# A change to a kernel

A Trainium2 kernel in raw Bass. Each change is traced through the code before it is run; then its result is given, and at the end why.

## The inputs

From the reference program:

~~~python
kernel_name = 'mk_flamingo_gated_d1_seqx_r4_4e4fe0'
~~~

The reference program's inputs, by name, type and shape:

~~~text
x: float32 [2, 1024, 256]
ctx_768: float32 [2, 64, 192]
g_xattn: float32 [1]
g_ffn: float32 [1]
L0_xattn_g_x: float32 [256]
L0_xattn_b_x: float32 [256]
L0_xattn_g_c: float32 [192]
L0_xattn_b_c: float32 [192]
L0_xattn_Wq: float32 [256, 1024]
L0_xattn_Wk: float32 [192, 1024]
L0_xattn_Wv: float32 [192, 1024]
L0_xattn_Wo: float32 [1024, 256]
L0_ffn_router_w: float32 [256, 8]
L0_ffn_router_b: float32 [8]
L0_ffn_w1: float32 [8, 256, 512]
L0_ffn_b1: float32 [8, 512]
L0_ffn_w2: float32 [8, 512, 256]
L0_ffn_b2: float32 [8, 256]
L0_ffn_sw1: float32 [2, 256, 512]
L0_ffn_sb1: float32 [2, 512]
L0_ffn_sw2: float32 [2, 512, 256]
L0_ffn_sb2: float32 [2, 256]
~~~

## The kernel

This version passes the check below. Parts that the changes do not touch are left out, as marked.

~~~python
import numpy as np
import concourse.bass as bass
from concourse import mybir
from contextlib import ExitStack
F32 = mybir.dt.float32
F32R = mybir.dt.float32r
I32 = mybir.dt.int32
U32 = mybir.dt.uint32
ALU = mybir.AluOpType
ACT = mybir.ActivationFunctionType
AX = mybir.AxisListType
P = 128
BATCH, SEQ, D = 2, 1024, 256
TOK = BATCH * SEQ
NT = TOK // P
TPB = SEQ // P
KD = D // P
H, DH, CTX, CDIM = 16, 64, 64, 192
NPAIR = H // 2
HJ = H * CTX
KC, CK = 2, CDIM // 2
E, S, HID = 8, 2, 512
HC = HID // P
SHC = S * HC
TOPK = 2
SLOT_TILES = TOK * TOPK // P + E - 1
SLOTS = SLOT_TILES * P
SUB = 256
TPS = SUB // P
NSUB = TOK // SUB
EARLY = 6
PAIRS = SHC // 2
BANK = 512
INNER = H * DH
EPS = 1e-5
SCALE = 1.0 / np.sqrt(DH)
# ... lines 37 to 44 stand in the diff
          router_w, router_b, w1, b1, w2, b2, sw1, sb1, sw2, sb2, out):
    st = ExitStack()
    with st:
        def sb(name, shape, dt=F32):
            return st.enter_context(nc.sbuf_tensor(name, shape, dt))
        def sem(name):
# ... lines 51 to 63 stand in the diff
        AT_W2 = AT_STEP + 2 * SUB * 2 + 2 * HT_WORDS
        END = AT_W2 + W_WORDS
# ... lines 66 to 70 left out
        def at_words(name, shape, word, dt=F32):
            return nc.alloc_sbuf_tensor_at(name, shape, dt, offset=origin + 4 * word)
# ... lines 73 to 79 stand in the diff
        VW = split("VW", [P, BATCH, NPAIR, D], AT_W + 2 * A_WORDS, AT_W + 3 * A_WORDS)
        w1_raw = at_words("w1_raw", [P, E, KD, HID], AT_W)
        w1_s = split("w1", [P, E, KD, HID], AT_W + W_WORDS, AT_W)
        w2_raw = at_words("w2_raw", [P, E, HC, D], AT_W2)
        w2_s = split("w2", [P, E, HC, D], AT_W2_HI, AT_W2)
# ... lines 85 to 92 left out
        def row_of(word, specs):
            got = []
# ... lines 95 to 99 left out
        (ctx_sb, cn, cnT, kbd, wqT), end = row_of(AT_W + 2 * A_WORDS, [
            ("ctx_sb", [P, CDIM], F32), ("cn", [P, CDIM], F32), ("cnT", [P, KC, P], F32),
            ("kbd", [P, NPAIR, BATCH, P], F32), ("wqT", [P, NPAIR, KD, P], F32)])
        assert end <= AT_W + 4 * A_WORDS
        (Eb0, Eb1, half_sum, zbuf, xn_raw, xn_hi, xn_lo, pt_hi, pt_lo, ybuf, yTb, vbd), scratch = row_of(AT_STEP, [
# ... lines 105 to 107 left out
            ("ybuf", [P, 2, D], F32), ("yTb", [P, 2, KD, P], F32), ("vbd", [P, NPAIR, BATCH, P], F32)])
# ... lines 109 to 118 stand in the diff
             ("iota_e_i", [P, E], I32), ("iota_tile_i", [P, NT], I32), ("iota_slot_i", [P, SLOT_TILES], I32),
             ("iota_e", [P, E], F32), ("iota_tile", [P, NT], F32), ("iota_slot", [P, SLOT_TILES], F32),
# ... lines 121 to 134 left out
        def shared_buffers(name, cols_at, stage_at):
            return (split(name + "_cols", [P, TPS, KD, P], cols_at, cols_at + KD * SUB),
                    at_words(name + "_stage", [P, 2, 2, SUB], stage_at),
# ... lines 138 to 150 stand in the diff
        gx_col, bx_col = (vec_col[:, SHC + i * KD:SHC + (i + 1) * KD] for i in range(2))
        gc_col, bc_col = (cvec_col[:, i * KC:(i + 1) * KC] for i in range(2))
# ... lines 153 to 158 left out
        tg = sb("tg", [P, 2])
        half_tg = sb("half_tg", [P, 1])
        minus_half = sb("minus_half", [P, NT])
        eps_col, warm = sb("eps_col", [P, 1]), sb("warm", [P, 1])
        stc, mvc, vec, rc = sb("stc", [P, 6]), sb("mvc", [P, 2]), sb("vec", [P, 1]), sb("rc", [P, 1])
# ... lines 164 to 172 stand in the diff
        ld_ctx, ld_cvec, ld_k, ld_v, ld_o, ld_small, ld_gate, ld_b2 = (
            sem(n) for n in ("ld_ctx", "ld_cvec", "ld_k", "ld_v", "ld_o", "ld_small", "ld_gate", "ld_b2"))
        NX, NQ = 4, 2
# ... lines 176 to 183 stand in the diff
        kv_zeroed, cvec_psum, cvec_ready, vec_psum, vec_ready, kv_psum, kv_ready, wqt_psum, wqt_ready = (
            sem(n) for n in ("kv_zeroed", "cvec_psum", "cvec_ready", "vec_psum", "vec_ready", "kv_psum", "kv_ready",
                             "wqt_psum", "wqt_ready"))
        fold_psum, fold_hi, fold_lo, vw_psum, vw_hi, vw_lo = (
            sem(n) for n in ("fold_psum", "fold_hi", "fold_lo", "vw_psum", "vw_hi", "vw_lo"))
        st1_ready, mv1_ready, r1_step, r1_ready, tg_ready, htg_ready = (
            sem(n) for n in ("st1_ready", "mv1_ready", "r1_step", "r1_ready", "tg_ready", "htg_ready"))
        z_ready, zt_psum, xn_raw_ready, xn_hi_ready, xn_ready, s_psum, max_ready, sub_ready, exp_ready = (
            sem(n) for n in ("z_ready", "zt_psum", "xn_raw_ready", "xn_hi_ready", "xn_ready", "s_psum", "max_ready",
                             "sub_ready", "exp_ready"))
# ... lines 194 to 201 stand in the diff
            sem(n) for n in ("sw_hi_ready", "sw_ready", "w1_hi_ready", "w1_ready", "w2_hi_ready", "w2_dve", "w2_pool"))
        route, chosen_ready, count_psum, dif_ready, ex_ready, pos_ready, routed_all = (
            sem(n) for n in ("route", "chosen_ready", "count_psum", "dif_ready", "ex_ready", "pos_ready", "routed_all"))
        cols_hi, cols_ready, comb_ready, ct_psum, bias_hi, cur_ready, sh_psum, sh_raw, sh_hi, sh_lo, acc_psum, acc_free = (
# ... lines 206 to 223 stand in the diff
        def peeled(t):
# ... lines 225 to 235 left out
        def attention(eng, step, before={}):
# ... lines 237 to 243 left out
            for i in range(LOOP1, STEPS.stop):
                if i in before:
                    before[i]()
                step(i, i % 2, lambda t: 0 <= t < NT, i)
# ... lines 248 to 259 stand in the diff
        def turn_of(c):
            return c - len(LATER)
# ... lines 262 to 266 left out
        def experts(eng):
# ... lines 268 to 271 left out
        def routed(eng, step, before={}):
            for s in range(ROUTED0):
                if s in before:
                    before[s]()
                step(s, s % 2, s)
            with eng.Fori(0, (ROUTED1 - ROUTED0) // UNROLL) as j:
                for u in range(UNROLL):
                    step(j * UNROLL + (u + ROUTED0), (u + ROUTED0) % 2, u + ROUTED0)
# ... lines 280 to 287 stand in the diff
        def _(sp):
# ... lines 289 to 292 left out
            sp.dma_start(wk_sb[0:CK], Wk.rearrange("(k p) n -> p k n", p=CK)).then_inc(ld_k, 16)
            n = NT // NX
            sp.dma_start(xs_all[:, 0:n, :], x_rows[:, 0:n, :]).then_inc(ld_x[0], 16)
            sp.dma_start(wv_sb[0:CK], Wv.rearrange("(k p) n -> p k n", p=CK)).then_inc(ld_v, 16)
            for i in range(1, NX):
                sp.dma_start(xs_all[:, i * n:(i + 1) * n, :], x_rows[:, i * n:(i + 1) * n, :]).then_inc(ld_x[i], 16)
# ... lines 299 to 307 left out
            sp.wait_ge(rows_zeroed, 1)
            for n in range(COPIES):
# ... lines 310 to 351 stand in the diff
            nc.gpsimd.memset(eps_col[:, :], EPS).then_inc(consts_a, 1)
            nc.gpsimd.memset(ones[:, :], 1.0).then_inc(consts_a, 1)
            pool.wait_ge(consts_a, 3)
            nc.gpsimd.affine_select(out=ident[:, :], in_=ones[:, :], compare_op=ALU.is_equal, fill=0.0, base=0,
                                    pattern=[[-1, P]], channel_multiplier=1).then_inc(consts, 1)
            nc.gpsimd.affine_select(out=before[:, :], in_=ones[:, :], compare_op=ALU.is_gt, fill=0.0, base=0,
                                    pattern=[[1, P]], channel_multiplier=-1).then_inc(consts, 1)
            nc.gpsimd.memset(kbd[:, :, :, :], 0.0).then_inc(kv_zeroed, 1)
            pool.wait_ge(cmv_ready, 1)
            nc.gpsimd.tensor_scalar(vec[:, :], mvc[:, 1:2], EPS, None, ALU.add).then_inc(cve_ready, 1)
            pool.wait_ge(cve_ready, 1)
            nc.gpsimd.tensor_tensor(rc[:, :], vec[:, :], minus_half[:, 0:1], ALU.pow).then_inc(crc_ready, 1)
            nc.gpsimd.memset(vbd[:, :, :, :], 0.0).then_inc(kv_zeroed, 1)
# ... lines 365 to 379 stand in the diff
                nc.gpsimd.tensor_tensor(ra[:, g], ve1[:, g], minus_half[:, g], ALU.pow).then_inc(r1_step, 1)
                pool.wait_ge(r1_step, n + 2)
                nc.gpsimd.tensor_tensor(rq[:, g], ra[:, g], ra[:, g], ALU.mult).then_inc(r1_step, 1)
                pool.wait_ge(r1_step, n + 3)
                nc.gpsimd.tensor_tensor(rq[:, g], rq[:, g], mv1[:, g, 1], ALU.mult).then_inc(r1_step, 1)
                pool.wait_ge(r1_step, n + 4)
                nc.gpsimd.tensor_scalar(rq[:, g], rq[:, g], EPS, None, ALU.add).then_inc(r1_step, 1)
                pool.wait_ge(r1_step, n + 5)
                nc.gpsimd.tensor_tensor(rb[:, g], rq[:, g], minus_half[:, g], ALU.pow).then_inc(r1_step, 1)
# ... lines 389 to 397 stand in the diff
                q = 1 - par
# ... lines 399 to 429 left out
            def columns_rest(c):
                pool.wait_ge(cols_hi, c + 1)
                nc.gpsimd.tensor_tensor(cols_l[:, :, :, :], yT[:, c * TPS:(c + 1) * TPS, :, :],
                                        cols_h[:, :, :, :].bitcast(F32), ALU.subtract).then_inc(cols_ready, 1)
            attention(pool, step, {-1: lambda: twice(1), NT - 2: beside_last})
            for c in LATER:
                for j in range(PAIRS):
                    pool.wait_ge(sh_hi, c * PAIRS + j + 1)
                    pair = slice(2 * j, 2 * j + 2)
                    nc.gpsimd.tensor_tensor(hT_l[:, pair, :], stage[:, j % 2, :, :], hT_h[:, pair, :].bitcast(F32),
# ... lines 440 to 464 stand in the diff
                act.dma_start(cvec_rows[n * KC:(n + 1) * KC, :], v.rearrange("(k p) -> k p", p=CK)).then_inc(ld_cvec, 16)
            act.wait_ge(consts_a, 1)
            nc.scalar.activation(warm[:, :], minus_half[:, 0:1], ACT.Exp)
            at_row = 0
            for v, n in ((sb1.rearrange("s (m p) -> (s m) p", p=P), SHC), (g_x.rearrange("(k p) -> k p", p=P), KD),
                         (b_x.rearrange("(k p) -> k p", p=P), KD), (b1.rearrange("e (m p) -> (e m) p", p=P), E * HC)):
                act.dma_start(vec_rows[at_row:at_row + n, :], v).then_inc(ld_small, 16)
# ... lines 472 to 511 left out
            def step(i, par, has, fixed):
# ... lines 513 to 544 left out
                if has(i - 1):
# ... lines 546 to 548 left out
                    src = bank[7][:, 0:D].rearrange("p (k n) -> p k n", k=KD)
# ... lines 550 to 557 stand in the diff
                    nc.scalar.activation(sw_s[0][:, piece], sw_raw[:, piece], ACT.Copy).then_inc(sw_hi_ready, 1)
# ... lines 559 to 565 stand in the diff
                    if not (peeled(c) and c * PAIRS + j < 2):
                        act.wait_ge(sh_lo, c * PAIRS + (j - 1))
                    for u in range(2):
                        last = nc.scalar.activation(stage[:, j % 2, u, :], bank[2 + j][:, u * SUB:(u + 1) * SUB], ACT.Gelu,
                                                    bias=sb1_col[:, 2 * j + u:2 * j + u + 1])
# ... lines 571 to 576 stand in the diff
                act.wait_ge(yt_ready, TPS)
                columns(0, early)
# ... lines 579 to 583 left out
            columns(1, early)
# ... lines 585 to 625 stand in the diff
                else:
# ... lines 627 to 633 stand in the diff
                    act.wait_ge(ht_lo, s)
# ... lines 635 to 637 left out
                last.then_inc(ht_raw, 1)
# ... lines 639 to 650 stand in the diff
                shared(c, late)
        @block.tensor
        def _(pe):
            pe.wait_ge(consts, 2)
# ... lines 655 to 720 left out
            def step(i, par, has, fixed):
# ... lines 722 to 768 left out
                def output(parts, start, stop):
                    b = i // TPB
                    n = 0
                    for p_part, v_part in parts:
                        for c in range(NPAIR):
                            last = nc.tensor.matmul(bank[1][:, 0:D], p_part[:, c, :],
                                                    v_part[:, at(b), c, :].rearrange("p b n -> p (b n)"),
                                                    start=start and n == 0, stop=stop and n == NPAIR - 1)
                            n += 1
                    return last
# ... lines 779 to 894 left out
            def step(s, par, u):
# ... lines 896 to 921 left out
            expert, fetch = experts(pe)
# ... lines 923 to 937 left out
        def _(dve):
# ... lines 939 to 978 left out
            def values_rest(pieces):
                for n in pieces:
# ... lines 981 to 983 left out
                    nc.vector.tensor_tensor(VW[1][:, b, c:c + 2, :], bank[VW_BANKS[n]].rearrange("p (c n) -> p c n", c=2),
                                            VW[0][:, b, c:c + 2, :].bitcast(F32), ALU.subtract).then_inc(vw_lo, 1)
            def small_things():
                dve.wait_ge(ld_b2, (2 + 2 * COPIES) * 16)
                nc.vector.tensor_copy(bias_rows[:, :], b2_rows[:, :]).then_inc(b2_hi, 1)
                dve.wait_ge(b2_hi, 1)
                r = slice(2 * GAP, 3 * GAP)
# ... lines 991 to 997 stand in the diff
            def alone():
                dve.wait_ge(consts, 2)
            def step(i, par, has, fixed):
                q = 1 - par
                if has(i - 1):
                    dve.wait_ge(o_psum, i)
                    row = xs_all[:, at(i - 1), :].rearrange("p a d -> p (a d)")
                    nc.vector.scalar_tensor_tensor(row, bank[1][:, 0:D], tg[:, 0:1], row, ALU.mult, ALU.add
                                                   ).then_inc(x1_ready, 1)
# ... lines 1007 to 1031 left out
                if has(i + 1):
                    alone()
                    dve.wait_ge(half_ready, i + 2)
                    nc.vector.tensor_reduce(sm[:, q, :], half_sum[:, :, :], AX.X, ALU.add).then_inc(sum_ready, 1)
# ... lines 1036 to 1039 left out
                    dve.wait_ge(tg_ready, 1)
                if has(i - 1):
# ... lines 1042 to 1048 stand in the diff
                if has(i + 2):
                    alone()
                    dve.wait_ge(s_psum, i + 3)
                    scores = psum[:, (2 + 2 * par) * BANK:(4 + 2 * par) * BANK].rearrange("p (h j) -> p h j", h=H)
                    nc.vector.tensor_reduce(mx[:, par, :], scores, AX.X, ALU.max).then_inc(max_ready, 1)
                if has(i - 2):
# ... lines 1055 to 1057 left out
                    nc.vector.tensor_tensor(lg[:, par, :], bank[0][:, 0:E], rb_bc[:, :], ALU.add).then_inc(l_ready, 1)
# ... lines 1059 to 1073 left out
            def columns_rest(c, buffers):
                cols_h, cols_l = buffers[0]
                dve.wait_ge(cols_hi, c + 1)
                nc.vector.tensor_tensor(cols_l[:, :, :, :], yT[:, bass.ds(c * TPS, TPS), :, :],
                                        cols_h[:, :, :, :].bitcast(F32), ALU.subtract).then_inc(cols_ready, 1)
# ... lines 1079 to 1084 left out
            def bias_weights(c, with_later=False):
                for n, b in enumerate((c, c - DELAY) if with_later else (c,)):
                    last = nc.vector.tensor_copy(
                        comb_cur[:, n, :, :].rearrange("p t (n e) -> p t n e", n=COPIES)[:, :, :, 0:BIAS_ROWS],
                        comb[:, bass.ds(b * TPS, TPS), :].unsqueeze(2).broadcast_to([P, TPS, COPIES, BIAS_ROWS]))
                last.then_inc(comb_ready, 1)
# ... lines 1091 to 1119 left out
            nc.vector.tensor_tensor(chosen[:, :, :], oh[:, 0, :, :], oh[:, 1, :, :], ALU.add).then_inc(chosen_ready, 1)
# ... lines 1121 to 1125 left out
            link(nc.vector.tensor_tensor(prob[:, 1, :], ex[:, :], prob[:, 0, :], ALU.mult))
            for k in range(TOPK):
# ... lines 1128 to 1134 stand in the diff
            for t in range(TPS):
# ... lines 1136 to 1165 left out
            nc.vector.tensor_copy(pos[:, :, :], pos_f[:, :, :]).then_inc(pos_ready, 1)
# ... lines 1167 to 1173 left out
            def w2_rest(e):
# ... lines 1175 to 1218 stand in the diff
                dve.wait_ge(ht_hi, s + 1)
                nc.vector.tensor_tensor(hr_lo[:, par, :, :], hr[:, :, :], hr_hi[:, par, :, :].bitcast(F32), ALU.subtract
                                        ).then_inc(ht_lo, 1)
            def step(s, par, u):
                if not peeled(s) or s >= 2:
                    dve.wait_ge(ht_raw, s - 1)
                nc.vector.tensor_copy(b1_cur[:, par, :], b1_col[:, bass.ds(expert(u) * HC, HC)]).then_inc(b1_ready, 1)
                dve.wait_ge(h_psum, s + 1)
# ... lines 1227 to 1261 stand in the diff
def kernel(**inputs):
# ... lines 1263 to 1276 left out
~~~

## The check

Each version is built for the chip and then run in the instruction-level simulator with its race detector on. The run must end, and the outputs must be finite and agree with the reference within bounds. A version can fail by a data race, a semaphore race, a deadlock, NaN or inf, wrong values, a read of memory that it has not written, or a refusal by the build. The simulator fills memory that was never written with NaN and refuses most reads of bytes that still belong to an earlier tile.

## Change 1, to the kernel above

~~~diff
--- before.py
+++ after.py
@@ -37,8 +37,9 @@
 BIAS_ROWS = E + S
 GROUPS = ((0, 4), (4, 8), (8, NT))
 LEAD = 4
-ROW = D + 1 + E
-IN_RING = 4
+GROUP_OUT = 4
+TABLE_FIRST = 4
+NAME = 3
 COPIES = 3
 GAP = 32
 def build(nc, x, ctx, g_xattn, g_ffn, g_x, b_x, g_c, b_c, Wq, Wk, Wv, Wo,
@@ -51,13 +52,14 @@
             return st.enter_context(nc.semaphore(name))
         psum = st.enter_context(nc.psum_tensor("psum", [P, 8 * BANK], F32))
         bank = [psum[:, i * BANK:(i + 1) * BANK] for i in range(8)]
-        x_slot = nc.dram_tensor("x_slot", [SLOTS, ROW], F32, kind="Internal").ap()
-        y_acc = nc.dram_tensor("y_acc", [TOK + SLOTS, D], F32, kind="Internal").ap()
+        y_rows = nc.dram_tensor("y_rows", [TOK, D], F32, kind="Internal").ap()
+        names = nc.dram_tensor("names", [SLOTS, NAME], F32, kind="Internal").ap()
+        y_tok = nc.dram_tensor("y_tok", [TOPK * TOK + SLOTS, D], F32, kind="Internal").ap()
         HT_WORDS, W_WORDS, SW_WORDS = SHC * SUB, E * HC * D, S * KD * HID
         AT_X = 0
         AT_COLS = AT_X + NT * D
         AT_Y = AT_COLS + 2 * KD * SUB
-        AT_YT = AT_Y + NT * ROW
+        AT_YT = AT_Y + 2 * KC * INNER
         AT_W = AT_YT + KD * TOK
         AT_SW = AT_W + 2 * W_WORDS
         AT_STEP = AT_SW + 4 * SW_WORDS
@@ -73,7 +75,6 @@
         def split(name, shape, hi_word, lo_word):
             return (at_words(name + "_hi", shape, hi_word, F32R), at_words(name + "_lo", shape, lo_word, F32R))
         xs_all = at_words("xs_all", [P, NT, D], AT_X)
-        y_all = at_words("y_all", [P, NT, ROW], AT_Y)
         yT = at_words("yT", [P, NT, KD, P], AT_YT)
         A_WORDS = BATCH * KD * HJ
         A = split("A", [P, BATCH, KD, HJ], AT_W, AT_W + A_WORDS)
@@ -109,10 +110,10 @@
         Eb = (Eb0, Eb1)
         NVEC, NCVEC = SHC + 2 * KD + E * HC, 2 * KC
         PADT, PADE = NT // 2, E // 2
-        (zero_row, vec_rows, cvec_rows, b2_rows, st1, ones, before, iota_e_i, iota_tile_i, iota_slot_i,
+        (no_names, vec_rows, cvec_rows, b2_rows, st1, ones, before, iota_e_i, iota_tile_i, iota_slot_i,
          iota_e, iota_tile, iota_slot, oh, chosen, run_t0, run_t1, run_e0, run_e1, full_tile, tiles_e, start_e, tot, place, picked, pos_f, passed,
          emap_f, val, idx, prob, dif, ex, den, mv1, ve1, ra, rq, rb, r1, mx, sm, rinv, lg, v8, i8), end = row_of(scratch, [
-             ("zero_row", [P, ROW], F32), ("vec_rows", [NVEC, P], F32), ("cvec_rows", [NCVEC, CK], F32),
+             ("no_names", [P, SLOT_TILES, NAME], F32), ("vec_rows", [NVEC, P], F32), ("cvec_rows", [NCVEC, CK], F32),
              ("b2_rows", [COPIES * GAP, D], F32),
              ("st1", [P, NT, 6], F32), ("ones", [P, P], F32),
              ("before", [P, P], F32),
@@ -138,13 +139,13 @@
                     split(name + "_hT", [P, SHC, SUB], stage_at + 4 * SUB, stage_at + 4 * SUB + HT_WORDS))
         early = shared_buffers("early", AT_COLS, AT_STEP)
         late = shared_buffers("late", AT_W + W_WORDS, AT_W + W_WORDS + 2 * KD * SUB)
-        y_late = at_words("y_late", [P, NT - EARLY * TPS, D], AT_W)
-        assert (NT - EARLY * TPS) * D <= W_WORDS and 2 * KD * SUB + 4 * SUB + 2 * HT_WORDS <= W_WORDS
+        y_got = [at_words(f"y_got{i}", [P, NT, D], AT_W + i * NT * D) for i in range(2)]
+        assert 2 * NT * D <= W_WORDS and 2 * KD * SUB + 4 * SUB + 2 * HT_WORDS <= W_WORDS
         (xsl, xsT_hi, xsT_lo, hs, hr, hr_hi, hr_lo, ysl), end = row_of(AT_STEP, [
-            ("xsl", [P, 2, ROW], F32), ("xsT_hi", [P, KD, P], F32R), ("xsT_lo", [P, KD, P], F32R),
+            ("xsl", [P, 2, D], F32), ("xsT_hi", [P, KD, P], F32R), ("xsT_lo", [P, KD, P], F32R),
             ("hs", [P, HID], F32), ("hr", [P, HC, P], F32), ("hr_hi", [P, 2, HC, P], F32R),
             ("hr_lo", [P, 2, HC, P], F32R), ("ysl", [P, 2, D], F32)])
-        assert end <= AT_W2 and ROW <= 2 * SUB
+        assert end <= AT_W2
         ident = sb("ident", [P, P])
         vec_col, cvec_col = sb("vec_col", [P, NVEC]), sb("cvec_col", [CK, NCVEC])
         sb1_col = vec_col[:, 0:SHC]
@@ -164,9 +165,8 @@
         st2, mv2, ve2, r2 = sb("st2", [P, 2, 6]), sb("mv2", [P, 2, 2]), sb("ve2", [P, 2]), sb("r2", [P, 2])
         pos = sb("pos", [P, TOPK, NT], I32)
         emap = sb("emap", [P, SLOT_TILES], I32)
-        dest = sb("dest", [P, SLOT_TILES], I32)
-        spare = sb("spare", [P, SLOT_TILES], I32)
-        w_cur = sb("w_cur", [P, IN_RING])
+        named = sb("named", [P, TOPK, NT, NAME])
+        table = sb("table", [P, SLOT_TILES, NAME])
         comb = sb("comb", [P, NT, BIAS_ROWS])
         comb_cur = sb("comb_cur", [P, 2, TPS, COPIES * GAP])
         bias_w = sb("bias_w", [COPIES * GAP, 2, SUB], F32R)
@@ -176,8 +176,8 @@
         ld_q = [sem(f"ld_q{i}") for i in range(NQ)]
         ld_x = [sem(f"ld_x{i}") for i in range(NX)]
         ld_sw, ld_w1, ld_w2 = (sem(n) for n in ("ld_sw", "ld_w1", "ld_w2"))
-        consts, consts_a, counters, zeros_ready, zero_filled, rows_zeroed, b2_hi, b2_ready = (
-            sem(n) for n in ("consts", "consts_a", "counters", "zeros_ready", "zero_filled", "rows_zeroed", "b2_hi",
+        consts, consts_a, counters, zeros_ready, names_filled, rows_zeroed, b2_hi, b2_ready = (
+            sem(n) for n in ("consts", "consts_a", "counters", "zeros_ready", "names_filled", "rows_zeroed", "b2_hi",
                              "b2_ready"))
         cst_ready, cmv_ready, cve_ready, crc_ready, cn_ready, cnt_psum, cnt_ready = (
             sem(n) for n in ("cst_ready", "cmv_ready", "cve_ready", "crc_ready", "cn_ready", "cnt_psum", "cnt_ready"))
@@ -194,8 +194,9 @@
         half_ready, sum_ready, rcp_ready, p_ready, pt_psum, pt_hi_ready, pt_lo_ready, o_psum = (
             sem(n) for n in ("half_ready", "sum_ready", "rcp_ready", "p_ready", "pt_psum", "pt_hi_ready", "pt_lo_ready",
                              "o_psum"))
-        x1_ready, st2_ready, mv2_ready, ve2_ready, r2_ready, y_ready, y_kept = (
-            sem(n) for n in ("x1_ready", "st2_ready", "mv2_ready", "ve2_ready", "r2_ready", "y_ready", "y_kept"))
+        x1_ready, st2_ready, mv2_ready, ve2_ready, r2_ready, y_ready = (
+            sem(n) for n in ("x1_ready", "st2_ready", "mv2_ready", "ve2_ready", "r2_ready", "y_ready"))
+        y_kept = [sem(f"y_kept{i}") for i in range(2)]
         yt_psum, yt_ready, l_psum, l_ready, val_ready, idx_ready, top_kept = (
             sem(n) for n in ("yt_psum", "yt_ready", "l_psum", "l_ready", "val_ready", "idx_ready", "top_kept"))
         sw_hi_ready, sw_ready, w1_hi_ready, w1_ready, w2_hi_ready, w2_dve, w2_pool = (
@@ -206,18 +207,20 @@
             sem(n) for n in ("cols_hi", "cols_ready", "comb_ready", "ct_psum", "bias_hi", "cur_ready", "sh_psum", "sh_raw",
                              "sh_hi", "sh_lo", "acc_psum", "acc_free"))
         names_ready, weights_kept, scattered = sem("names_ready"), sem("weights_kept"), sem("scattered")
+        table_loaded, pair_summed, summed = sem("table_loaded"), sem("pair_summed"), sem("summed")
+        got = [sem(f"got{i}") for i in range(NT // GROUP_OUT)]
         xsl_loaded = [sem(f"xsl_loaded{i}") for i in range(2)]
         xt_psum, xt_hi, xt_lo, b1_ready, h_psum, h_ready, ht_psum, ht_raw, ht_hi, ht_lo, ye_psum, ye_ready = (
             sem(n) for n in ("xt_psum", "xt_hi", "xt_lo", "b1_ready", "h_psum", "h_ready", "ht_psum", "ht_raw", "ht_hi",
                              "ht_lo", "ye_psum", "ye_ready"))
         y_stored = [sem(f"y_stored{i}") for i in range(2)]
-        base_stored, late_loaded, bias_psum = sem("base_stored"), sem("late_loaded"), sem("bias_psum")
+        bias_psum = sem("bias_psum")
         out_ready, out_stored = sem("out_ready"), sem("out_stored")
         x_rows = x.rearrange("b (t p) d -> p (b t) d", p=P)
         out_rows = out.rearrange("b (t p) d -> p (b t) d", p=P)
-        x_slot_tiles = x_slot.rearrange("(s p) d -> s p d", p=P)
-        y_acc_tiles = y_acc[0:TOK, :].rearrange("(t p) d -> p t d", p=P)
-        out_flat = out.rearrange("b t d -> (b t) d")
+        y_row_tiles = y_rows.rearrange("(t p) d -> t p d", p=P)
+        name_tiles = names.rearrange("(s p) c -> p s c", p=P)
+        y_tiles = [y_tok[i * TOK:(i + 1) * TOK, :].rearrange("(t p) d -> p t d", p=P) for i in range(TOPK)]
         block = st.enter_context(nc.Block())
         def at(t):
             return bass.ds(t, 1)
@@ -248,12 +251,12 @@
         SW_PIECES = LOOP1 - LOOP0
         SW_PIECE = 2 * SW_WORDS // SW_PIECES
         SPLIT = 2
-        W1_PER = 3
-        W1_REST = E - W1_PER * (EARLY - 2 - SPLIT)
-        W2_EARLY = (5, 6)
-        W2_LAST, W2_THEN = (7, 1, 2), (3, 4, 0)
-        W2_SPLIT = (*W2_EARLY, *W2_LAST, *W2_THEN)
-        W2_POOL, W2_DVE = (5, 6, 1, 3), (7, 2, 4, 0)
+        W1_HI = {1: (0, 1, 2), 2: (3, 4, 5, 6), 3: (7,)}
+        W2_HI = {3: (1, 2, 3), 4: (4, 5, 6), 5: (7,)}
+        W1_LO = {2: (0, 1, 2), 3: (3, 4, 5), 4: (6, 7)}
+        W2_LO = {4: (1,), 5: (2, 3, 4)}
+        W2_SPLIT = (1, 2, 3, 4, 5, 6, 7, 0)
+        W2_POOL, W2_DVE = (5, 6), (1, 2, 3, 4, 7, 0)
         LATER = (0, 1)
         DELAY = 3
         HALVES = (range(0, PAIRS // 2), range(PAIRS // 2, PAIRS))
@@ -280,8 +283,10 @@
             for s in range(ROUTED1, SLOT_TILES):
                 step(s, s % 2, s)
         LAST = NSUB - 1
-        BASE = ((0, (EARLY - 1) * TPS), ((EARLY - 1) * TPS, EARLY * TPS))
-        EARLY_ROWS = EARLY * TPS * P
+        GROUPS_OUT = (3, 0, 1, 2)
+        assert EARLY * TPS == 3 * GROUP_OUT
+        def group(g):
+            return slice(g * GROUP_OUT, (g + 1) * GROUP_OUT)
         def tiles_before(s, par):
             return (s // 2) * 16 if peeled(s) else (s - par) * 8
         @block.sync
@@ -310,42 +315,39 @@
                 sp.dma_start(b2_rows[n * GAP:n * GAP + E, :], b2).then_inc(ld_b2, 16)
                 sp.dma_start(b2_rows[n * GAP + E:n * GAP + BIAS_ROWS, :], sb2).then_inc(ld_b2, 16)
             sp.wait_ge(zeros_ready, 3)
-            sp.dma_start(x_slot_tiles.rearrange("s p d -> p s d"),
-                         zero_row[:, :].unsqueeze(1).broadcast_to([P, SLOT_TILES, ROW])).then_inc(zero_filled, 16)
-            sp.wait_ge(o_psum, NT)
+            sp.dma_start(names.rearrange("(p j) c -> p j c", p=P), no_names[:, :, :]).then_inc(names_filled, 16)
+            def keep_y(t):
+                sp.wait_ge(y_ready, t + 1)
+                sp.dma_start(y_row_tiles[t], ybuf[:, t % 2, :]).then_inc(y_kept[t % 2], 16)
+            for t in range(NT - 4):
+                keep_y(t)
+            sp.wait_ge(s_psum, NT)
             sp.dma_start(w1_raw[:, :, :, :], w1.rearrange("e (k p) n -> p e k n", p=P)).then_inc(ld_w1, 16)
+            for t in range(NT - 4, NT):
+                keep_y(t)
             sp.wait_ge(routed_all, 1)
             sp.wait_ge(pos_ready, 1)
-            sp.wait_ge(zero_filled, 16)
+            sp.wait_ge(names_filled, 16)
             sp.dma_start(w2_raw[:, :, :, :], w2.rearrange("e (m p) n -> p e m n", p=P)).then_inc(ld_w2, 16)
             sp.wait_ge(scattered, 16 * TOPK * NT)
-            for s in range(2):
-                sp.wait_ge(sh_lo, EARLY * PAIRS - 1 + s)
-                sp.dma_start(xsl[:, s, :], x_slot_tiles[s]).then_inc(xsl_loaded[s], 16)
-            def load(s, par):
-                sp.wait_ge(xt_lo, s - 1)
-                sp.dma_start(xsl[:, par, :], x_slot_tiles[at(s)].rearrange("a p d -> p (a d)")
-                             ).then_inc(xsl_loaded[par], 16)
-            def keep_base(first, end):
-                sp.dma_start(y_acc_tiles[:, first:end, :], xs_all[:, first:end, :]).then_inc(base_stored, 16)
-            keep_base(EARLY * TPS, NT)
-            for first, end in BASE:
-                sp.wait_ge(acc_free, end + 2)
-                keep_base(first, end)
-            with sp.Fori(0, (SLOT_TILES - 3) // 2) as j:
-                for u in range(2):
-                    load(j * 2 + (u + 2), u)
-            load(SLOT_TILES - 1, (SLOT_TILES - 1) % 2)
+            for first, end in ((0, TABLE_FIRST), (TABLE_FIRST, SLOT_TILES)):
+                sp.dma_start(table[:, first:end, :], name_tiles[:, first:end, :]).then_inc(table_loaded, 16)
             sp.wait_ge(ye_psum, SLOT_TILES)
             sp.wait_ge(y_stored[0], 16 * ((SLOT_TILES + 1) // 2))
             sp.wait_ge(y_stored[1], 16 * (SLOT_TILES // 2))
-            sp.dma_start(y_late[:, :, :], y_acc_tiles[:, EARLY * TPS:NT, :]).then_inc(late_loaded, 16)
-            sp.dma_start(out_flat[0:EARLY_ROWS, :].rearrange("(a n) d -> a (n d)", a=P),
-                         y_acc[0:EARLY_ROWS, :].rearrange("(a n) d -> a (n d)", a=P)).then_inc(out_stored, 16)
-            for t in range(EARLY * TPS, NT):
-                sp.wait_ge(out_ready, t - EARLY * TPS + 1)
-                sp.dma_start(out_rows[:, t, :], xs_all[:, t, :]).then_inc(out_stored, 16)
-            sp.wait_ge(out_stored, 16 * (1 + NT - EARLY * TPS))
+            for g in GROUPS_OUT:
+                for i in range(TOPK):
+                    sp.dma_start(y_got[i][:, group(g), :], y_tiles[i][:, group(g), :]).then_inc(got[g], 16)
+            def store_late(c):
+                for t in range(c * TPS, (c + 1) * TPS):
+                    sp.wait_ge(out_ready, t - EARLY * TPS + 1)
+                    sp.dma_start(out_rows[:, t, :], xs_all[:, t, :]).then_inc(out_stored, 16)
+            store_late(EARLY)
+            for n, g in enumerate(GROUPS_OUT[1:]):
+                sp.wait_ge(summed, n + 2)
+                sp.dma_start(out_rows[:, group(g), :], xs_all[:, group(g), :]).then_inc(out_stored, 16)
+            store_late(EARLY + 1)
+            sp.wait_ge(out_stored, 16 * (len(GROUPS_OUT) - 1 + NT - EARLY * TPS))
         @block.gpsimd
         def _(pool):
             nc.gpsimd.memset(minus_half[:, :], -0.5).then_inc(consts_a, 1)
@@ -365,15 +367,19 @@
             nc.gpsimd.iota(iota_e_i[:, :], [[1, E]], base=0, channel_multiplier=0).then_inc(counters, 1)
             nc.gpsimd.iota(iota_tile_i[:, :], [[P, NT]], base=0, channel_multiplier=0).then_inc(counters, 1)
             nc.gpsimd.iota(iota_slot_i[:, :], [[1, SLOT_TILES]], base=0, channel_multiplier=0).then_inc(counters, 1)
-            nc.gpsimd.iota(spare[:, :], [[P, SLOT_TILES]], base=TOK, channel_multiplier=1).then_inc(counters, 1)
+            for k in range(TOPK):
+                nc.gpsimd.iota(named[:, k, :, 0:1].bitcast(I32), [[P, NT], [1, 1]], base=0, channel_multiplier=1
+                               ).then_inc(names_ready, 1)
+                nc.gpsimd.iota(named[:, k, :, 1:2].bitcast(I32), [[P, NT], [1, 1]], base=k * TOK, channel_multiplier=1
+                               ).then_inc(names_ready, 1)
             nc.gpsimd.memset(comb_cur[:, :, :], 0.0).then_inc(counters, 1)
-            nc.gpsimd.memset(zero_row[:, 0:D], 0.0).then_inc(zeros_ready, 1)
-            nc.gpsimd.memset(zero_row[:, D + 1:], 0.0).then_inc(zeros_ready, 1)
-            nc.gpsimd.iota(zero_row[:, D:D + 1].bitcast(I32), [[1, 1]], base=TOK + SLOTS, channel_multiplier=0
-                           ).then_inc(zeros_ready, 1)
-            def twice(group):
-                first, end = GROUPS[group]
-                g, n = slice(first, end), group * 6
+            nc.gpsimd.memset(no_names[:, :, 0:1], 0.0).then_inc(zeros_ready, 1)
+            nc.gpsimd.memset(no_names[:, :, 2:3], 0.0).then_inc(zeros_ready, 1)
+            nc.gpsimd.iota(no_names[:, :, 1:2].bitcast(I32), [[1, SLOT_TILES], [1, 1]], base=TOPK * TOK,
+                           channel_multiplier=SLOT_TILES).then_inc(zeros_ready, 1)
+            def twice(n_group):
+                first, end = GROUPS[n_group]
+                g, n = slice(first, end), n_group * 6
                 pool.wait_ge(mv1_ready, end)
                 nc.gpsimd.tensor_scalar(ve1[:, g], mv1[:, g, 1], EPS, None, ALU.add).then_inc(r1_step, 1)
                 pool.wait_ge(r1_step, n + 1)
@@ -389,9 +395,6 @@
                 pool.wait_ge(r1_step, n + 6)
                 nc.gpsimd.tensor_tensor(r1[:, g], ra[:, g], rb[:, g], ALU.mult).then_inc(r1_ready, 1)
             def beside_last():
-                pool.wait_ge(kv_psum, 4)
-                nc.gpsimd.iota(y_all[:, :, D:D + 1].bitcast(I32), [[P, NT], [1, 1]], base=0, channel_multiplier=1
-                               ).then_inc(names_ready, 1)
                 columns_rest(0)
             twice(0)
             def step(i, par, has, fixed):
@@ -440,25 +443,42 @@
                                             ALU.subtract).then_inc(sh_lo, 1)
                 columns_rest(c + 1)
             pool.wait_ge(pos_ready, 1)
-            pool.wait_ge(y_kept, NT)
-            pool.wait_ge(zero_filled, 16)
-            pool.wait_ge(names_ready, 1)
+            pool.wait_ge(names_filled, 16)
+            pool.wait_ge(names_ready, 2 * TOPK)
             pool.wait_ge(weights_kept, 1)
             for k in range(TOPK):
                 for t in range(NT):
-                    nc.gpsimd.indirect_dma_start(x_slot, bass.IndirectOffsetOnAxis(ap=pos[:, k, t:t + 1], axis=0),
-                                                 y_all[:, t, :], None).then_inc(scattered, 16)
+                    nc.gpsimd.indirect_dma_start(names, bass.IndirectOffsetOnAxis(ap=pos[:, k, t:t + 1], axis=0),
+                                                 named[:, k, t, :], None).then_inc(scattered, 16)
+            def gather(s):
+                if s < 2:
+                    pool.wait_ge(table_loaded, 32)
+                if s >= 2:
+                    pool.wait_ge(xt_psum, s - 1)
+                nc.gpsimd.indirect_dma_start(xsl[:, s % 2, :], None, y_rows,
+                                             bass.IndirectOffsetOnAxis(ap=table[:, s, 0:1].bitcast(I32), axis=0)
+                                             ).then_inc(xsl_loaded[s % 2], 16)
+            def scatter(s):
+                pool.wait_ge(ye_ready, s + 1)
+                nc.gpsimd.indirect_dma_start(y_tok, bass.IndirectOffsetOnAxis(ap=table[:, s, 1:2].bitcast(I32), axis=0),
+                                             ysl[:, s % 2, :], None).then_inc(y_stored[s % 2], 16)
+            for kept in y_kept:
+                pool.wait_ge(kept, 16 * NT // 2)
+            pool.wait_ge(sh_lo, EARLY * PAIRS - 1)
+            gather(0)
+            pool.wait_ge(sh_lo, EARLY * PAIRS)
+            gather(1)
             for e in W2_POOL:
                 pool.wait_ge(w2_hi_ready, W2_SPLIT.index(e) + 1)
                 nc.gpsimd.tensor_tensor(w2_s[1][:, e, :, :], w2_raw[:, e, :, :], w2_s[0][:, e, :, :].bitcast(F32),
                                         ALU.subtract).then_inc(w2_pool, 1)
-            pool.wait_ge(base_stored, 16 * (1 + len(BASE)))
             for s in range(SLOT_TILES):
-                pool.wait_ge(ye_ready, s + 1)
-                if s:
-                    pool.wait_ge(y_stored[(s - 1) % 2], 16 * ((s + 1) // 2))
-                nc.gpsimd.indirect_dma_start(y_acc, bass.IndirectOffsetOnAxis(ap=dest[:, s:s + 1], axis=0),
-                                             ysl[:, s % 2, :], None, compute_op=ALU.add).then_inc(y_stored[s % 2], 16)
+                if s + 2 < SLOT_TILES:
+                    gather(s + 2)
+                if s >= 3:
+                    scatter(s - 3)
+            for s in range(SLOT_TILES - 3, SLOT_TILES):
+                scatter(s)
         @block.scalar
         def _(act):
             for n, v in enumerate((g_c, b_c)):
@@ -550,8 +570,6 @@
                     nc.scalar.activation(yTb[:, q, :, :], src, ACT.Copy)
                     nc.scalar.activation(yT[:, at(i - 1), :, :].rearrange("p a k n -> p (a k) n"), src, ACT.Copy
                                          ).then_inc(yt_ready, 1)
-                    nc.scalar.activation(y_all[:, at(i - 1), 0:D].rearrange("p a d -> p (a d)"), ybuf[:, q, :], ACT.Copy
-                                         ).then_inc(y_kept, 1)
                 if fixed is None:
                     act.wait_ge(ld_sw, 32)
                     piece = bass.ds((i - LOOP0) * SW_PIECE, SW_PIECE)
@@ -559,7 +577,18 @@
             def columns(c, buffers):
                 nc.scalar.activation(buffers[0][0][:, :, :, :], yT[:, bass.ds(c * TPS, TPS), :, :], ACT.Copy
                                      ).then_inc(cols_hi, 1)
-            def shared(c, buffers, pairs=range(PAIRS)):
+            def w1_copy(e):
+                if e == 0:
+                    act.wait_ge(ld_w1, 16)
+                nc.scalar.activation(w1_s[0][:, e, :, :], w1_raw[:, e, :, :], ACT.Copy).then_inc(w1_hi_ready, 1)
+            W2_FREE = {1: 0, 2: 0, 3: 0, 4: 0, 5: 2, 6: 4, 7: 6, 0: 6}
+            def w2_copy(e):
+                if e == W2_SPLIT[0]:
+                    act.wait_ge(ld_w2, 16)
+                if W2_FREE[e]:
+                    act.wait_ge(cols_ready, W2_FREE[e])
+                nc.scalar.activation(w2_s[0][:, e, :, :], w2_raw[:, e, :, :], ACT.Copy).then_inc(w2_hi_ready, 1)
+            def shared(c, buffers, pairs=range(PAIRS), copies=()):
                 _, stage, (hT_h, _) = buffers
                 for j in pairs:
                     act.wait_ge(sh_psum, c * PAIRS + (j + 1))
@@ -571,6 +600,8 @@
                     last.then_inc(sh_raw, 1)
                     act.wait_ge(sh_raw, c * PAIRS + (j + 1))
                     nc.scalar.activation(hT_h[:, 2 * j:2 * j + 2, :], stage[:, j % 2, :, :], ACT.Copy).then_inc(sh_hi, 1)
+                    if j < len(copies):
+                        copies[j]()
             def warm_gelu():
                 nc.scalar.activation(warm[:, :], minus_half[:, 0:1], ACT.Gelu)
             def first_columns():
@@ -585,41 +616,25 @@
             act.wait_ge(dif_ready, 1)
             nc.scalar.activation(ex[:, :], dif[:, :], ACT.Exp).then_inc(ex_ready, 1)
             warm_gelu()
-            shared(1, early)
-            columns(2, early)
-            def w1_round(experts):
-                for e in experts:
-                    nc.scalar.activation(w1_s[0][:, at(e), :, :], w1_raw[:, at(e), :, :], ACT.Copy
-                                         ).then_inc(w1_hi_ready, 1)
-            def w2_round(e):
-                nc.scalar.activation(w2_s[0][:, e, :, :], w2_raw[:, e, :, :], ACT.Copy).then_inc(w2_hi_ready, 1)
-            act.wait_ge(ld_w1, 16)
-            with act.Fori(SPLIT, EARLY - 2) as c:
-                shared(c, early)
-                columns(c + 1, early)
-                w1_round((c - SPLIT) * W1_PER + n for n in range(W1_PER))
-            shared(EARLY - 2, early)
-            columns(EARLY - 1, early)
-            w1_round(range(E - W1_REST, E))
-            act.wait_ge(ld_w2, 16)
-            act.wait_ge(cols_ready, EARLY - 1)
-            for e in W2_EARLY:
-                w2_round(e)
-            shared(EARLY - 1, early)
-            act.wait_ge(cols_ready, EARLY)
-            act.wait_ge(scattered, 16 * TOPK * NT)
-            for e in W2_LAST:
-                w2_round(e)
+            def copies(c):
+                return ([lambda e=e: w1_copy(e) for e in W1_HI.get(c, ())]
+                        + [lambda e=e: w2_copy(e) for e in W2_HI.get(c, ())])
+            act.wait_ge(o_psum, NT)
+            for c in range(1, EARLY):
+                shared(c, early, copies=copies(c))
+                if c + 1 < EARLY:
+                    columns(c + 1, early)
+            w2_copy(0)
             def turned(s, par):
                 act.wait_ge(xt_psum, s + 1)
                 nc.scalar.activation(xsT_hi[:, :, :], bank[par][:, 0:D].rearrange("p (k n) -> p k n", k=KD), ACT.Copy
                                      ).then_inc(xt_hi, 1)
-            def output(s, par, ring):
+            def output(s, par):
                 act.wait_ge(ye_psum, s + 1)
                 if not peeled(s) or s >= 2:
                     act.wait_ge(y_stored[par], tiles_before(s, par))
                 nc.scalar.activation(ysl[:, par, :], bank[6 + par][:, 0:D], ACT.Identity,
-                                     scale=w_cur[:, ring:ring + 1]).then_inc(ye_ready, 1)
+                                     scale=table[:, at(s), 2:3].rearrange("p a c -> p (a c)")).then_inc(ye_ready, 1)
             def step(s, par, u):
                 if not peeled(s) or s + 1 < SLOT_TILES:
                     turned(s + 1, 1 - par)
@@ -627,7 +642,7 @@
                     act.wait_ge(h_psum, SLOT_TILES)
                     columns(EARLY, late)
                 if not peeled(s) or s >= 2:
-                    output(s - 2, par, (u - 2) % IN_RING)
+                    output(s - 2, par)
                 act.wait_ge(ht_psum, s + 1)
                 act.wait_ge(b1_ready, s + 1)
                 if not peeled(s) or s >= 1:
@@ -639,12 +654,11 @@
                 act.wait_ge(ht_raw, s + 1)
                 nc.scalar.activation(hr_hi[:, par, :, :], hr[:, :, :], ACT.Copy).then_inc(ht_hi, 1)
             act.wait_ge(sh_lo, EARLY * PAIRS)
+            act.wait_ge(table_loaded, 32)
             turned(0, 0)
-            for e in W2_THEN:
-                w2_round(e)
             routed(act, step)
             for s in (SLOT_TILES - 2, SLOT_TILES - 1):
-                output(s, s % 2, s % IN_RING)
+                output(s, s % 2)
             shared(EARLY, late)
             for c in range(EARLY + 1, NSUB):
                 columns(c, late)
@@ -991,7 +1005,7 @@
                 nc.vector.tensor_tensor(bias_rows[r, :], b2_rows[r, :], bias_rows[r, :].bitcast(F32), ALU.subtract
                                         ).then_inc(b2_ready, 1)
                 nc.vector.tensor_scalar(half_tg[:, :], tg[:, 1:2], 1.0 / S, None, ALU.mult).then_inc(htg_ready, 1)
-                dve.wait_ge(counters, 5)
+                dve.wait_ge(counters, 4)
                 nc.vector.tensor_copy(iota_e[:, :], iota_e_i[:, :]).then_inc(htg_ready, 1)
                 nc.vector.tensor_copy(iota_tile[:, :], iota_tile_i[:, :]).then_inc(htg_ready, 1)
                 nc.vector.tensor_copy(iota_slot[:, :], iota_slot_i[:, :]).then_inc(htg_ready, 1)
@@ -1042,7 +1056,7 @@
                     dve.wait_ge(r2_ready, i)
                     if fixed is None or i >= 3:
                         dve.wait_ge(yt_psum, i - 2)
-                        dve.wait_ge(y_kept, i - 2)
+                        dve.wait_ge(y_kept[q], tiles_before(i - 1, q))
                     row = xs_all[:, at(i - 1), :].rearrange("p a d -> p (a d)")
                     nc.vector.tensor_scalar(ybuf[:, q, :], row, mv2[:, q, 0:1], r2[:, q:q + 1], ALU.subtract, ALU.mult
                                             ).then_inc(y_ready, 1)
@@ -1128,7 +1142,8 @@
                 link(nc.vector.tensor_tensor(ohp[:, k, :, :], oh[:, k, :, :],
                                              prob[:, k, :].unsqueeze(2).broadcast_to([P, NT, E]), ALU.mult))
             link(nc.vector.tensor_tensor(place[:, :, :], ohp[:, 0, :, :], ohp[:, 1, :, :], ALU.add))
-            nc.vector.tensor_scalar(y_all[:, :, D + 1:], place[:, :, :], tg[:, 1:2], None, ALU.mult
+            dve.wait_ge(names_ready, 2 * TOPK)
+            nc.vector.tensor_scalar(named[:, :, :, 2], prob[:, :, :], tg[:, 1:2], None, ALU.mult
                                     ).then_inc(weights_kept, 1)
             link(nc.vector.memset(comb[:, :, :], 1.0))
             link(nc.vector.tensor_scalar(comb[:, :, 0:E], place[:, :, :], float(S), None, ALU.mult))
@@ -1175,44 +1190,39 @@
                 dve.wait_ge(w2_hi_ready, W2_SPLIT.index(e) + 1)
                 nc.vector.tensor_tensor(w2_s[1][:, e, :, :], w2_raw[:, e, :, :], w2_s[0][:, e, :, :].bitcast(F32),
                                         ALU.subtract).then_inc(w2_dve, 1)
-            def hidden_rests(c, buffers, before={}, with_later=False):
+            def w1_rest(e):
+                dve.wait_ge(w1_hi_ready, e + 1)
+                nc.vector.tensor_tensor(w1_s[1][:, e, :, :], w1_raw[:, e, :, :], w1_s[0][:, e, :, :].bitcast(F32),
+                                        ALU.subtract).then_inc(w1_ready, 1)
+            def hidden_rests(c, buffers, with_later=False, rests=()):
                 for j in range(PAIRS):
-                    if j in before:
-                        before[j]()
                     hidden_rest(c, j, buffers)
                     if j == 1:
                         bias_split(c, 2 if with_later else 1)
+                    if j < len(rests):
+                        rests[j]()
                 if with_later:
                     add_later(c)
-            def w1_rests(experts, before):
-                for n, e in enumerate(experts):
-                    dve.wait_ge(w1_hi_ready, before + (n + 1))
-                    nc.vector.tensor_tensor(w1_s[1][:, at(e), :, :], w1_raw[:, at(e), :, :],
-                                            w1_s[0][:, at(e), :, :].bitcast(F32), ALU.subtract).then_inc(w1_ready, 1)
+            def rests(c):
+                return ([lambda e=e: w1_rest(e) for e in W1_LO.get(c, ())]
+                        + [lambda e=e: w2_rest(e) for e in W2_LO.get(c, ())])
             def add_step(c):
                 for t in range(TPS):
                     add_shared(c, t, acc_free)
             bias_weights(SPLIT)
-            hidden_rests(SPLIT, early)
+            hidden_rests(SPLIT, early, rests=rests(SPLIT))
             columns_rest(SPLIT + 1, early)
-            with dve.Fori(DELAY, DELAY + len(LATER)) as c:
+            for c in range(DELAY, DELAY + len(LATER)):
                 bias_weights(c, with_later=True)
-                first = (c - DELAY) * W1_PER
-                w1_rests([first + n for n in range(W1_PER)], first)
                 add_step(c - 1)
-                hidden_rests(c, early, with_later=True)
+                hidden_rests(c, early, with_later=True, rests=rests(c))
                 columns_rest(c + 1, early)
             bias_weights(EARLY - 1)
-            w1_rests(range(E - W1_REST, E), E - W1_REST)
             add_step(EARLY - 2)
-            hidden_rests(EARLY - 1, early)
+            hidden_rests(EARLY - 1, early, rests=rests(EARLY - 1))
             bias_weights(EARLY)
-            w2_rest(W2_DVE[0])
-            def turned(s, par, u):
+            def turned(s, par):
                 dve.wait_ge(xt_hi, s + 1)
-                ring = u % IN_RING
-                nc.vector.tensor_tensor(dest[:, at(s)], xsl[:, par, D:D + 1].bitcast(I32), spare[:, at(s)], ALU.min)
-                nc.vector.tensor_copy(w_cur[:, ring:ring + 1], xsl[:, par, bass.ds(expert(u) + (D + 1), 1)])
                 nc.vector.tensor_tensor(xsT_lo[:, :, :], bank[par][:, 0:D].rearrange("p (k n) -> p k n", k=KD),
                                         xsT_hi[:, :, :].bitcast(F32), ALU.subtract).then_inc(xt_lo, 1)
             def hidden_left(s, par):
@@ -1227,35 +1237,42 @@
                 nc.vector.tensor_copy(hs[:, :], bank[2 + par][:, :]).then_inc(h_ready, 1)
                 if not peeled(s) or s + 1 < SLOT_TILES:
                     fetch(s + 1, u + 1)
-                    turned(s + 1, 1 - par, u + 1)
+                    turned(s + 1, 1 - par)
                 if not peeled(s) or s >= 1:
                     hidden_left(s - 1, 1 - par)
                 if peeled(s) and s + 1 == SLOT_TILES:
                     columns_rest(EARLY, late)
             expert, fetch = experts(dve)
             fetch(0, 0)
-            turned(0, 0, 0)
-            w2_rest(W2_DVE[1])
+            turned(0, 0)
+            w2_rest(7)
             add_step(EARLY - 1)
-            routed(dve, step, {1: lambda: w2_rest(W2_DVE[2]), 2: lambda: w2_rest(W2_DVE[3])})
+            routed(dve, step, {1: lambda: w2_rest(0)})
             hidden_left(SLOT_TILES - 1, (SLOT_TILES - 1) % 2)
+            def add_got(n):
+                g = GROUPS_OUT[n]
+                dve.wait_ge(got[g], 16 * TOPK)
+                nc.vector.tensor_tensor(y_got[0][:, group(g), :], y_got[0][:, group(g), :], y_got[1][:, group(g), :],
+                                        ALU.add).then_inc(pair_summed, 1)
+                dve.wait_ge(pair_summed, n + 1)
+                nc.vector.tensor_tensor(xs_all[:, group(g), :], xs_all[:, group(g), :], y_got[0][:, group(g), :],
+                                        ALU.add).then_inc(summed, 1)
             def add_last(c):
-                if c == EARLY:
-                    dve.wait_ge(late_loaded, 16)
                 for t in range(TPS):
                     dve.wait_ge(acc_psum, c * TPS + (t + 1))
                     nc.vector.scalar_tensor_tensor(xs_all[:, c * TPS + t, :], bank[6 + t][:, 0:D], half_tg[:, 0:1],
-                                                   y_late[:, (c - EARLY) * TPS + t, :], ALU.mult, ALU.add)\
-                        .then_inc(out_ready, 1)
+                                                   xs_all[:, c * TPS + t, :], ALU.mult, ALU.add).then_inc(out_ready, 1)
                 if c < LAST:
                     dve.wait_ge(out_ready, (c - EARLY + 1) * TPS)
                     dve.sem_inc(acc_free, TPS)
-            for c in range(EARLY, NSUB):
-                hidden_rests(c, late)
-                if c < LAST:
-                    bias_weights(c + 1)
-                    columns_rest(c + 1, late)
-                add_last(c)
+            hidden_rests(EARLY, late)
+            bias_weights(LAST)
+            columns_rest(LAST, late)
+            add_got(0)
+            dve.wait_ge(summed, 1)
+            add_last(EARLY)
+            hidden_rests(LAST, late, rests=[lambda: add_got(1), lambda: add_got(2), lambda: add_got(3)])
+            add_last(LAST)
 _INS = ['x', 'ctx_768', 'g_xattn', 'g_ffn', 'L0_xattn_g_x', 'L0_xattn_b_x', 'L0_xattn_g_c', 'L0_xattn_b_c', 'L0_xattn_Wq',
         'L0_xattn_Wk', 'L0_xattn_Wv', 'L0_xattn_Wo', 'L0_ffn_router_w', 'L0_ffn_router_b', 'L0_ffn_w1', 'L0_ffn_b1',
         'L0_ffn_w2', 'L0_ffn_b2', 'L0_ffn_sw1', 'L0_ffn_sb1', 'L0_ffn_sw2', 'L0_ffn_sb2']
~~~

### Trace

1. Hunks in order.
- Constants: `ROW` and `IN_RING` go; `GROUP_OUT`, `TABLE_FIRST` and `NAME` come.
- DRAM: `x_slot`/`y_acc` become `y_rows`, `names`, `y_tok`. `AT_YT` moves to `AT_Y + 4096`.
- SBUF: `y_all` and `y_late` go; `y_got` at `AT_W`; `zero_row` becomes `no_names`; `xsl` narrows to D; `dest`, `spare`, `w_cur` become `named`, `table`.
- Semaphores: `y_kept` is a pair raised by DMA; `table_loaded`, `pair_summed`, `summed`, `got` are new.
- Schedules: `W1_HI`..`W2_POOL`.
- sync: `keep_y`, earlier w1 load, table loads, y_got loads, stores.
- gpsimd: iotas, name scatters, gather/scatter. scalar: copies inside `shared`, scale from `table`. vector: `y_kept[q]`, weights into `named`, rests, `add_got`.

2. Names. SLOT_TILES = 32+7 = 39, SLOTS = 4992. `no_names` entry (p, j) is slot 39p+j: token 0, destination 4096+39p+j, weight 0.0. The destination stays inside y_tok's 4096+4992 rows, and each is unique. `zeros_ready` gets 3 increments and the wait is 3; `counters` now gets 3 iotas plus the memset, and the wait is 4. The scatters wait for `names_filled`, `names_ready` 4 and `weights_kept`. Each (k, token) row of y_tok is therefore written once.

3. Weights. Do DVE and Pool collide in `named`? `dve.wait_ge(names_ready, 2 * TOPK)` stands before the column-2 write, and `prob` is already linked. Shapes [P,2,16] agree.

4. `ybuf` reuse inside attention. Tile s on slot q waits `y_kept[q]` for (s//2)*16. Tile 2 needs 16, tile 9 needs 64, tile 15 needs 112. One store per slot is in flight, so the count identifies its store. Tile 15's wait covers tile 13's store, and tile 14's wait covers tile 12's. No DVE wait covers the stores of tiles 14 and 15.

5. SP order: can `sp.wait_ge(s_psum, NT)` after keep_y(11) block? Scores of tile 15 are consumed in DVE step 13, and y of tile 14 is first to need tile 12's store, at step 15. No cycle. `w1_raw` (8192 words at AT_W) covers exactly A hi and lo, whose readers end with s_psum 16; w1 hi goes over VW, and `act.wait_ge(o_psum, NT)` covers that.

6. w2 hi placement. The defining line of `AT_W2_HI` is left out. The `W2_FREE` numbers fit expert 0 on early cols, 1-4 on the 4096 words of AT_Y, and 5, 6, 7 on yT chunks 0-1, 2-3, 4-5. The waits 2, 4, 6 match, and `w2_copy(0)` follows sh_psum 24. Rests: w1_rest(0..2) at c=2 need ACT's c=1 copies; w2_rest(1) at c=4 needs a c=3 copy; w2_rest(2..4) at c=5 need copies made by c=4. No reversed wait appears.

7. w2_raw: what is read there when SP loads it? AT_W2 = AT_STEP + 2*256*2 + 2*2048 = AT_STEP + 5120, and w2_raw takes 8192 words from there. The row from AT_STEP holds Eb0, Eb1, half_sum, zbuf, xn_raw, xn_hi, xn_lo, pt_hi, pt_lo, then ybuf. Some shapes are left out, but use implies sizes: Eb 1024 each (16 heads by 64), half_sum about 512, zbuf at least 256, the xn parts at least 256 each, pt 1024 each (8 pairs by 128). The sum before ybuf is at least about 5632, and even without half_sum it reaches 5120. So ybuf most likely lies at 5632..6144 or later, inside w2_raw.

8. Who orders the last reads of ybuf before that load? SP issues `sp.dma_start(y_row_tiles[t], ybuf[:, t % 2, :])` for t = 14, 15, then waits `routed_all`, `pos_ready`, `names_filled` and issues `sp.dma_start(w2_raw...)`. The first two come from the routing chain, which reads top-k results, not stores. `names_filled` belongs to the fill of `names`. Step 4 showed that the DVE waits stop one store per slot short. The only full wait is Pool's `pool.wait_ge(kept, 16 * NT // 2)`, placed after the scatters, and nothing returns it to SP before the w2 load.

9. Does sharing SP's queue close it? The Trainium skill's DMA page says that DMAs through one engine or queue are not ordered, that a completion semaphore is the ordering to rely on, and that nothing orders DMAs across the 16 engines. It grants that when a later descriptor completes, an earlier one on that ring has finished reading; whether that places the later write after the earlier read throughout the transfer is not said. The kernel waits `names_filled` on SP before this same load although Pool waits for it itself; `no_names` sits in the scratch behind ybuf, so that wait guards the same kind of overwrite. The removed version read ybuf for y_all by ACT, whose later Exp (`ex_ready`) led into pos_ready; that link left with the copy. The stores would normally finish long before, so values stay right, but the pair likely counts as unordered.

10. Gathers. xsl occupies words 0..512, stage slot 0. sh_lo 23 means pair 2 of chunk 5 is done, so slot 0 is free. gather(s) waits xt_psum s-1: s=2 needs tile 0 turned, s=20 tile 18, s=38 tile 36. PE is the only remaining reader of xsl, and its `xsl_loaded` lines are left out. Pool waits both y_kept at 128 (8 stores each) and table_loaded 32.

11. Scatters. Iteration s gathers s+2 and scatters s-3. output(s-3) sits in ACT step s-1 and needs scatter(s-5), issued at iteration s-2. There is no cycle; the last three follow the loop. Per-parity y_stored has one DMA in flight.

12. Tail. y_got loads follow ye_psum 39 and the final y_stored counts (320 and 304), and w1 lo is finished by then. got waits 32. add_got(0) covers tiles 12..15 and add_last waits summed 1. out_stored: 3+4 = 7 stores, 112. The `tensor_tensor` operands of `add_got` all start at partition 0.

13. Space: named and table add 213 words, dest/spare/w_cur remove 82, and AT_YT saves 144. No growth.

14. Weighing. The one open pair is the DMA reads of ybuf for tiles 14 and 15 against the w2_raw write, with no completion wait between them. It rests on an inferred offset and on same-queue DMAs counting as unordered. The rest closes. The forecast is that the race detector reports this pair; if queue order is honoured there, the version passes.

Verdict before the run: it fails with a data race (chance of passing: 42 in 100).

### Result

The version passed the check. It also gave the right result on a Trainium2 chip.

## Why change 1 passed

A near version failed with a semaphore race:

~~~text
SemaphoreRace: DVE (I-5626) waits for semaphore $176 y_kept >= 16, which can be met by SP (I-180) (incremented it to 16) and also by SP (I-182) (incremented it to 32): on hardware the wait may pass after either.
~~~

From that version to this one:

~~~diff
--- before.py
+++ after.py
@@ -195,6 +195,7 @@
             sem(n) for n in ("half_ready", "sum_ready", "rcp_ready", "p_ready", "pt_psum", "pt_hi_ready", "pt_lo_ready",
                              "o_psum"))
-        x1_ready, st2_ready, mv2_ready, ve2_ready, r2_ready, y_ready, y_kept = (
-            sem(n) for n in ("x1_ready", "st2_ready", "mv2_ready", "ve2_ready", "r2_ready", "y_ready", "y_kept"))
+        x1_ready, st2_ready, mv2_ready, ve2_ready, r2_ready, y_ready = (
+            sem(n) for n in ("x1_ready", "st2_ready", "mv2_ready", "ve2_ready", "r2_ready", "y_ready"))
+        y_kept = [sem(f"y_kept{i}") for i in range(2)]
         yt_psum, yt_ready, l_psum, l_ready, val_ready, idx_ready, top_kept = (
             sem(n) for n in ("yt_psum", "yt_ready", "l_psum", "l_ready", "val_ready", "idx_ready", "top_kept"))
@@ -318,5 +319,5 @@
             def keep_y(t):
                 sp.wait_ge(y_ready, t + 1)
-                sp.dma_start(y_row_tiles[t], ybuf[:, t % 2, :]).then_inc(y_kept, 16)
+                sp.dma_start(y_row_tiles[t], ybuf[:, t % 2, :]).then_inc(y_kept[t % 2], 16)
             for t in range(NT - 4):
                 keep_y(t)
@@ -462,5 +463,6 @@
                 nc.gpsimd.indirect_dma_start(y_tok, bass.IndirectOffsetOnAxis(ap=table[:, s, 1:2].bitcast(I32), axis=0),
                                              ysl[:, s % 2, :], None).then_inc(y_stored[s % 2], 16)
-            pool.wait_ge(y_kept, 16 * NT)
+            for kept in y_kept:
+                pool.wait_ge(kept, 16 * NT // 2)
             pool.wait_ge(sh_lo, EARLY * PAIRS - 1)
             gather(0)
@@ -1055,5 +1057,5 @@
                     if fixed is None or i >= 3:
                         dve.wait_ge(yt_psum, i - 2)
-                        dve.wait_ge(y_kept, (i - 2) * 16)
+                        dve.wait_ge(y_kept[q], tiles_before(i - 1, q))
                     row = xs_all[:, at(i - 1), :].rearrange("p a d -> p (a d)")
                     nc.vector.tensor_scalar(ybuf[:, q, :], row, mv2[:, q, 0:1], r2[:, q:q + 1], ALU.subtract, ALU.mult
~~~

The easiest place to break is the reuse of `ybuf`, whose copy-out moved from an ACT copy to an SP DMA. Its two slots allow two stores in flight.

The deciding rule is the Trainium skill's (DMA: Bandwidth & Descriptors): each engine of a DMA adds to the semaphore separately, so in-flight slots need separate semaphores where a wait is for only one of them.

In the near version both slots raised one `y_kept`, and DVE waited for `(i - 2) * 16`. The message names DVE I-5626 waiting for 16, which SP I-180 or I-182 could meet. These are likely the stores of tiles 0 and 1, against the wait before tile 2 (i = 3).

Here `.then_inc(y_kept[t % 2], 16)` meets `dve.wait_ge(y_kept[q], tiles_before(i - 1, q))`. Tile 2 needs 16 on slot 0, tile 3 needs 16 on slot 1, and tile 15 needs 112 after seven stores on slot 1. Store t+2 waits for `y_ready` t+3, which DVE raises only after store t is counted, so one store per semaphore is in flight. Pool then waits for 128 on each, all sixteen stores, before the first gather reads `y_rows`.

The trace in hindsight. The forecast was wrong. Step 4 had the right argument: "One store per slot is in flight, so the count identifies its store." It did not contrast this with a shared semaphore.

Steps 7 to 9 then let a `ybuf`/`w2_raw` race decide. Step 7's "most likely lies at 5632..6144" rests on summed sizes; the lines that fix the offset of `ybuf` are left out. Step 9's link, that the checker counts these same-queue DMAs as unordered, was not shown either. The skill page says that an earlier write may still be unfinished, but that when a later descriptor in one queue of one DMA engine completes, the earlier one has finished reading; across engines nothing is ordered. Step 14 named both conditions and still ranked the pair first.

The run reported no such pair. Whether the bytes do not overlap or the checker orders them is not shown; SP prints no completion wait for tiles 14 and 15 before the w2 load. That a delayed store could harm a chip is neither shown nor excluded by one right result.

To carry over. When a double-buffered copy-out becomes a DMA, check that slots whose stores can be in flight together have separate semaphores where a wait is for only one of those stores, and that the slot's next store is ordered after the wait for the last one, or after the last one's increments. A race inferred from an unprinted buffer offset should not outweigh that.
